# A change to a kernel

A Trainium2 kernel in raw Bass. Each change is traced through the code before it is run; then its result is given, and at the end why.

## The inputs

From the reference program:

~~~python
kernel_name = 'mk_recurrent_d4_jaxref_r8_51d1ce'
~~~

The reference program's inputs, by name, type and shape:

~~~text
L0_attn_x: float32 [16, 256, 128]
L0_attn_mask: bool [256, 256]
L0_attn_Wq: float32 [128, 128]
L0_attn_Wk: float32 [128, 128]
L0_attn_Wv: float32 [128, 128]
L0_attn_Wout: float32 [128, 128]
L0_ffn_Win: float32 [128, 64]
L0_ffn_bin_: float32 [64]
L0_ffn_W1: float32 [64, 16]
L0_ffn_b1: float32 [64, 16]
L0_ffn_W2: float32 [64, 16]
L0_ffn_b2: float32 [64]
L0_ffn_Wout: float32 [64, 128]
L0_ffn_bout: float32 [128]
L1_attn_W_q: float32 [128, 128]
L1_attn_b_q: float32 [128]
L1_attn_W_k: float32 [128, 128]
L1_attn_b_k: float32 [128]
L1_attn_W_v: float32 [128, 128]
L1_attn_b_v: float32 [128]
L1_attn_W_o: float32 [128, 128]
L1_attn_b_o: float32 [128]
L1_ffn_Ws: float32 [8, 128]
L1_ffn_bs: float32 [8]
L1_ffn_W1: float32 [8, 128, 128]
L1_ffn_b1: float32 [8, 128]
L1_ffn_W2: float32 [8, 128, 128]
L1_ffn_b2: float32 [8, 128]
L2_attn_ln_g: float32 [128]
L2_attn_ln_b: float32 [128]
L2_attn_W_in: float32 [128, 512]
L2_attn_conv_w: float32 [256, 1, 4]
L2_attn_conv_b: float32 [256]
L2_attn_W_xp: float32 [256, 40]
L2_attn_W_dt: float32 [8, 256]
L2_attn_dt_bias: float32 [256]
L2_attn_A_log: float32 [256, 16]
L2_attn_D_skip: float32 [256]
L2_attn_W_out: float32 [256, 128]
L2_ffn_Wr: float32 [128, 16]
L2_ffn_br: float32 [16]
L2_ffn_W1: float32 [16, 128, 512]
L2_ffn_b1: float32 [16, 512]
L2_ffn_W2: float32 [16, 512, 128]
L2_ffn_b2: float32 [16, 128]
L3_attn_Wq: float32 [128, 128]
L3_attn_bq: float32 [128]
L3_attn_Wk: float32 [128, 128]
L3_attn_bk: float32 [128]
L3_attn_Wv: float32 [128, 128]
L3_attn_bv: float32 [128]
L3_attn_Wg: float32 [128, 1]
L3_attn_bg: float32 [1]
L3_ffn_wqkv: float32 [2, 128, 1536]
L3_ffn_q_scale: float32 [2, 64]
L3_ffn_k_scale: float32 [2, 64]
L3_ffn_wo: float32 [2, 512, 128]
L3_ffn_ln_g: float32 [2, 128]
L3_ffn_ln_b: float32 [2, 128]
L3_ffn_w1: float32 [2, 128, 682]
L3_ffn_b1: float32 [2, 682]
L3_ffn_w2: float32 [2, 341, 128]
L3_ffn_b2: float32 [2, 128]
~~~

## The kernel

This version passes the check below. Parts that the changes do not touch are left out, as marked.

~~~python
import concourse.bass as bass
from concourse import mybir
from contextlib import ExitStack
from collections import namedtuple
import numpy as np
F32 = mybir.dt.float32
BF16 = mybir.dt.bfloat16
ALU = mybir.AluOpType
ACT = mybir.ActivationFunctionType
AX = mybir.AxisListType
D = 128
SEQ = 256
NB = 2
T = NB * SEQ
TT = T // 128
NH, DH = 16, 8
NA, NR = 2, 4
# ... lines 18 to 27 left out
DEPTH, LH, LD, WIN = 2, 8, 64, 64
LI = LH * LD
HIDL = int(D * 4 * 2 / 3)
# ... lines 31 to 35 left out
NORM_SCALE = float(2 ** 16)
# ... lines 37 to 44 left out
CONSTS = [("ident", 128), ("mean", 128), ("centre", 128), ("ones", 128), ("before", 128), ("sumsel", 128), ("bd8", 128), ("bd32", 128),
          ("unpad", NA * 128), ("kmask", 2), ("kadd", 4), ("decrow", SEQ), ("dectok", 2), ("rank8", E1), ("rank16", E2),
          ("dist", 2 * SEQ), ("qcos", SEQ), ("qsin", SEQ), ("kcos", SEQ), ("ksin", SEQ),
          ("window", 4 * 128), ("expert", E2), ("states", 56), ("statesel", 128), ("rowsel", 512), ("tile", TILES), ("full", TOKENS // 128), ("eps", 1), ("one", 1), ("aeps", 1), ("pow", 1), ("lnnorm", 1), ("normlow", 1), ("normhigh", 1)]
W0 = [("q", NA * 128), ("k", NA * 128), ("v", 128), ("out", NA * 128), ("w2", 1024), ("win", 128), ("w1c", 8),
      ("b1c", 8), ("binc", 1), ("w2c", 8), ("woutm", 128), ("b2m", 1), ("bout", 1)]
W1 = [("q", 128), ("kv", 256), ("o", 128), ("bq", 1), ("bkv", 256), ("bo", 1), ("s", E1), ("bs", E1),
      ("w1", E1 * 128), ("b1", E1), ("w2", E1 * 128), ("b2", 128)]
# ... lines 53 to 55 left out
W3F_LAYER = [("qkv", 3 * LI), ("qs", 2), ("ks", 2), ("o", 4 * 128), ("lg", 1), ("lb", 1), ("wa", HIDL), ("wg", HIDL),
       ("ba", 3), ("bgl", 3), ("w2", 3 * 128), ("b2", 1)]
W3F = [(f"{n}{l}", w) for l in range(DEPTH) for n, w in W3F_LAYER]
# ... lines 59 to 69 left out
def semaphores(nc, ctx, names):
    return record(**{n: ctx.enter_context(nc.semaphore(n)) for n in names.split()})
# ... lines 72 to 85 left out
    nc.all_engine_barrier(sem_only=True)
LN_SEMS = "ln_centred ln_square ln_var ln_rstd xn_ready "
GATE_SEMS = "gate_log gate_arg gate_sigmoid "
# ... lines 89 to 94 stand in the diff
def ln_tensor(nc, pe, s, c, src, PB, n=0):
    for h, half in HALVES:
        nc.tensor.matmul(PB[:, h, 0:T // 2], c.centre, src[:, half], start=True, stop=True).then_inc(s.ln_centred, 1)
    for h, half in HALVES:
        pe.wait_ge(s.ln_square, 2 * n + h + 1)
        nc.tensor.matmul(PB[:, 2 + h, 0:T // 2], c.mean, c.lnsq[:, half], start=True, stop=True).then_inc(s.ln_var, 1)
def ln_scalar(nc, act, s, c, PB, link, n=0):
    for h, half in HALVES:
        act.wait_ge(s.ln_centred, 2 * n + h + 1)
        nc.scalar.activation(c.lnsq[:, half], PB[:, h, 0:T // 2], ACT.Square).then_inc(s.ln_square, 1)
    for h, half in HALVES:
        act.wait_ge(s.ln_var, 2 * n + h + 1)
        link(nc.scalar.activation(c.lnr[:, half], PB[:, 2 + h, 0:T // 2], ACT.Ln, bias=c.eps))
        nc.scalar.activation(c.lnr[:, half], c.lnr[:, half], ACT.Exp, scale=-0.5).then_inc(s.ln_rstd, 1)
def ln_vector(nc, dve, s, c, dst, PB, link, n=0):
    for h, half in HALVES:
        dve.wait_ge(s.ln_rstd, 2 * n + h + 1)
        r, u = c.lnr[:, half], c.lnt[:, half]
        link(nc.vector.tensor_tensor(u, r, r, ALU.mult))
        link(nc.vector.scalar_tensor_tensor(out=u, in0=PB[:, 2 + h, 0:T // 2], scalar=c.eps, in1=u, op0=ALU.add, op1=ALU.mult))
        link(nc.vector.scalar_tensor_tensor(out=u, in0=u, scalar=-3.0, in1=r, op0=ALU.add, op1=ALU.mult))
        last = nc.vector.scalar_tensor_tensor(out=dst[:, half], in0=PB[:, h, 0:T // 2], scalar=-0.5, in1=u, op0=ALU.mult, op1=ALU.mult)
    return last
def divide(nc, dst, num, den, recip, tmp, link):
    link(nc.vector.tensor_tensor(tmp, den, recip, ALU.mult))
    link(nc.vector.scalar_tensor_tensor(out=tmp, in0=tmp, scalar=-2.0, in1=recip, op0=ALU.add, op1=ALU.mult))
    return nc.vector.scalar_tensor_tensor(out=dst, in0=num, scalar=-1.0, in1=tmp, op0=ALU.mult, op1=ALU.mult)
def gate_log(nc, s, c, link):
    for h, half in HALVES:
        link(nc.scalar.activation(c.ga[:, half], c.Y[:, half], ACT.Abs))
        link(nc.scalar.activation(c.ga[:, half], c.ga[:, half], ACT.Exp, scale=-1.0))
        nc.scalar.activation(c.ga[:, half], c.ga[:, half], ACT.Ln, bias=c.one).then_inc(s.gate_log, 1)
def gate_exp(nc, act, s, c, n=0):
    for h, half in HALVES:
        act.wait_ge(s.gate_arg, 2 * n + h + 1)
        nc.scalar.activation(c.gb[:, half], c.gb[:, half], ACT.Exp).then_inc(s.gate_sigmoid, 1)
def gate_scalar(nc, act, s, c, link, n=0):
# ... lines 132 to 135 left out
def gate_vector(nc, dve, s, c, link, n=0):
    gate_times(nc, c, link)
    gate_finish(nc, dve, s, c, link, n)
def gate_finish(nc, dve, s, c, link, n=0):
    for h, half in HALVES:
# ... lines 141 to 143 left out
    for h, half in HALVES:
# ... lines 145 to 147 left out
ATT_SEMS = ("scores_ready max_taken turned qm_ready st_ready exp_done weighed_dve weighed_pool q_ready k_ready v_ready q_copied "
            "k0_copied k1_copied v_copied ctx_ready ctx_copied den_ready den_logged recip_ready z_ready att_ready att_done ")
# ... lines 150 to 167 left out
def att_tensor(nc, pe, s, c, w, b, PB, w_out, masked, beside=None):
    VT, MXP = c.VT, c.MXP
# ... lines 170 to 183 left out
    def turn_max(n):
        pe.wait_ge(s.max_taken, 2 * n + 2)
        if n >= 3:
            pe.wait_ge(s.ctx_copied, (n - 1) // 2)
# ... lines 188 to 208 left out
    def values(j):
        a, sq = divmod(j, NB)
        if masked:
            pe.wait_ge(s.weighed_dve, NR + 2 * j + 1)
            pe.wait_ge(s.weighed_pool, (NR - 1) * (2 * j + 1))
        else:
            pe.wait_ge(s.exp_done, 2 * NR * (j + 1))
# ... lines 216 to 222 left out
    def totals(a):
        pe.wait_ge(s.ctx_copied, 2 * (a + 1))
# ... lines 225 to 244 left out
    for a in range(NA):
        pe.wait_ge(s.z_ready, a + 1)
        if a == 0:
            pe.wait_ge(s.exp_done, NR * BATCHES)
        last = nc.tensor.matmul(PB[:, 4, :], w_out[:, a * 128:(a + 1) * 128], b.Z[:, a, :], start=a == 0, stop=a == NA - 1)
    last.then_inc(s.att_ready, 1)
def copy_query(nc, act, s, b, PB, a, bias):
    act.wait_ge(s.q_ready, a + 1)
    nc.scalar.activation(b.QP[:, a, :], PB[:, 5 * a, :], ACT.Identity, scale=float(DH) ** -0.5,
                         bias=0.0 if bias is None else bias[:, a:a + 1]).then_inc(s.q_copied, 1)
def copy_keys_scalar(nc, act, s, c, b, PB, kadd):
    act.wait_ge(s.k_ready, 2)
    for i in range(2):
        nc.scalar.activation(b.KP[:, 1, i, :], PB[:, 6, :], ACT.Identity, scale=c.kmask[:, i:i + 1],
                             bias=kadd[:, 2 + i:3 + i]).then_inc(s.k1_copied, 1)
# ... lines 260 to 264 left out
def copy_values(nc, dve, s, c, w, PB, masked):
    dve.wait_ge(s.v_ready, 1)
    for i in range(2):
        dst = c.VT[:, :, i::2, DH * i:DH * i + DH]
        src = PB[:, 4, :].rearrange("p (t h i d) -> p i t h d", t=TT, i=2, d=DH)[:, i]
        if masked:
            bias = w.bv.rearrange("p (h i d) -> p i h d", i=2, d=DH)[:, i].unsqueeze(1).broadcast_to([128, TT, NH // 2, DH])
# ... lines 272 to 275 left out
def att_scalar(nc, act, s, c, b, PB, link, beside=None):
    def exps(u):
        act.wait_ge(s.st_ready, u + 1)
        if u >= PSLOTS:
            act.wait_ge(s.ctx_ready, (u - PSLOTS) // (2 * NR) + 1)
        nc.scalar.activation(b.PT[:, u % PSLOTS].rearrange("p k q -> p (k q)"), PB[:, 4 + u % STBANKS, :],
                             ACT.Exp).then_inc(s.exp_done, 1)
    def copy_context(j):
        act.wait_ge(s.ctx_ready, j + 1)
        nc.scalar.activation(b.OS[:, j // NB, j % NB * SEQ:(j % NB + 1) * SEQ], PB[:, 7, 0:SEQ], ACT.Copy).then_inc(s.ctx_copied, 1)
    def invert(a):
        act.wait_ge(s.den_ready, a + 1)
        nc.scalar.activation(b.LG[:], PB[:, a, :], ACT.Ln).then_inc(s.den_logged, 1)
        act.wait_ge(s.den_logged, a + 1)
        nc.scalar.activation(b.RG[:, a, :], b.LG[:], ACT.Exp, scale=-1.0).then_inc(s.recip_ready, 1)
# ... lines 291 to 307 left out
def att_vector(nc, dve, s, c, b, PB, link, masked, before=None, beside=None):
    def take_max(n):
        dve.wait_ge(s.scores_ready, n + 1)
        dst = c.MXP[:, n % 2].rearrange("p t (r c) -> p r t c", c=32)
# ... lines 312 to 315 left out
    def add_max(n):
# ... lines 317 to 320 left out
        if n >= 2:
            dve.wait_ge(s.st_ready, NR * (n - 1))
# ... lines 323 to 351 left out
def layer0(nc, c, w, PB):
    with ExitStack() as ctx:
        s = semaphores(nc, ctx, L0_SEMS)
        b = att_buffers(nc, ctx, "l0", H=[8, T])
        with nc.Block() as block:
# ... lines 357 to 381 left out
            def _(act):
# ... lines 383 to 385 left out
                def hidden_layer(part):
                    for i in ((0, 2), (4, 6), ())[part]:
                        act.wait_ge(s.hid_vector, 4)
                        nc.scalar.activation(b.H[:, i, :], PB[:, 2, :], ACT.Relu, scale=w.w1c[:, i:i + 1],
                                             bias=w.b1c[:, i:i + 1]).then_inc(s.hid_scalar, 1)
# ... lines 391 to 397 left out
            def _(dve):
# ... lines 399 to 402 left out
                ln_vector(nc, dve, s, c, c.XN[:], PB, link).then_inc(s.xn_ready, 1)
# ... lines 404 to 423 left out
def layer1(nc, c, w, r, it, x, x_mid, s_mid, PB):
    with ExitStack() as ctx:
        s = semaphores(nc, ctx, L1_SEMS)
# ... lines 427 to 429 left out
        with nc.Block() as block:
            @block.tensor
            def _(pe):
# ... lines 433 to 494 left out
                nc.tensor.matmul(PB[:, 3, :], w.b2[0:E1, :], b.OT[0:E1, :], start=False, stop=True).then_inc(s.ffn_ready, 1)
# ... lines 496 to 500 left out
            def _(act):
# ... lines 502 to 505 left out
                nc.scalar.activation(b.EX[:], b.LO[:], ACT.Exp).then_inc(s.route_exp, 1)
                act.wait_ge(s.q_ready, 1)
                nc.scalar.activation(b.QF[:], PB[:, 1, :], ACT.Relu, bias=w.bq).then_inc(s.qf_relu, 1)
# ... lines 509 to 512 left out
                nc.scalar.activation(b.RG[:], b.LG[:], ACT.Exp, scale=-1.0).then_inc(s.recip_ready, 1)
                for e in range(E1):
# ... lines 515 to 517 left out
                    nc.scalar.activation(b.H[:, e % 2, :], PB[:, 4 + e % 2, :], ACT.Relu, bias=w.b1[:, e:e + 1]).then_inc(s.hid_done, 1)
            @block.vector
            def _(dve):
                link = Link(dve, s.dve_link)
                ln_vector(nc, dve, s, c, c.XN[:], PB, link).then_inc(s.xn_ready, 1)
# ... lines 523 to 545 left out
                nc.vector.tensor_copy(b.PX[:], b.SM[:].unsqueeze(2).broadcast_to([128, TT, 128])).then_inc(s.pmax_ready, 1)
# ... lines 547 to 581 left out
            def _(pool):
                nc.gpsimd.memset(b.KV[:, :, 256:257].rearrange("p t o -> p (t o)"), 1.0).then_inc(s.ones_set, 1)
                pool.wait_ge(s.qf_relu, 1)
                nc.gpsimd.tensor_tensor(b.QF[:].rearrange("p (s n) -> p s n", n=SEQ), b.QF[:].rearrange("p (s n) -> p s n", n=SEQ),
                                        c.decrow.unsqueeze(1).broadcast_to([128, NB, SEQ]), ALU.mult).then_inc(s.qf_ready, 1)
        clear(nc, s)
def place_tokens(nc, c, r, soft, tiles, x_mid, s_mid, y_mid):
    with ExitStack() as ctx:
        s = record(**semaphores(nc, ctx, "dve_link places_ready padded")._asdict(), scattered=soft.soft0)
# ... lines 591 to 619 left out
def layer2_route(nc, c, w, r, soft, x_mid, s_mid, y_mid, xn_mid, xs_mid, PB):
    with ExitStack() as ctx:
        s = record(**semaphores(nc, ctx, ROUTE_SEMS)._asdict(), scattered0=soft.soft0, scattered1=soft.soft1)
# ... lines 623 to 628 left out
        loaded, saved, scattered = (s.loaded0, s.loaded1), (s.saved0, s.saved1), (s.scattered0, s.scattered1)
# ... lines 630 to 632 left out
        with nc.Block() as block:
            @block.sync
            def _(sp):
                def load(i):
                    sp.dma_start(b.YI[:, i % 2], y_mid[i * T:(i + 1) * T, :].rearrange("(t p) d -> p t d", p=128)).then_inc(loaded[i % 2], 16)
# ... lines 638 to 835 left out
def layer2_mix(nc, c, w, wf, r, xn_mid, s_mid, xs_mid, ys_mid, PB):
    with ExitStack() as ctx:
# ... lines 838 to 843 left out
        seq = lambda x: x.rearrange("p (s t) -> p s t", t=SEQ)
# ... lines 845 to 852 left out
        with nc.Block() as block:
# ... lines 854 to 894 left out
            def _(pe):
                def head(k, step):
# ... lines 897 to 907 left out
                    elif step == 3 or step == 4:
# ... lines 909 to 913 left out
                        nc.tensor.matmul(seq(PB[:, LANE, :]), w.win[:, (2 + h) * 128:(3 + h) * 128], XS, start=True, stop=True).then_inc(s.xz_ready, 1)
# ... lines 915 to 1041 left out
            def _(act):
                link = Link(act, s.act_link)
                act.preload_act_table_set(EXP_LN)
                def head(k, step):
# ... lines 1046 to 1049 left out
                    elif step == 1:
# ... lines 1051 to 1053 left out
                        nc.scalar.activation(c.lnt[:], c.lnr[:], ACT.Square).then_inc(s.ln_rstd, 1)
# ... lines 1055 to 1060 left out
                    elif step == 5 or step == 6:
# ... lines 1062 to 1066 left out
                        nc.scalar.activation(b.XC[:, p, h, :], PB[:, LANE, :], ACT.Identity, bias=w.cb[:, h:h + 1]).then_inc(s.x_copied, 1)
# ... lines 1068 to 1076 left out
                    elif step == 9 or step == 10:
                        h = step - 9
                        act.wait_ge(s.dt_ready, 2 * k + h + 1)
                        nc.scalar.activation(b.DL[:, p, h, :], PB[:, LANE, :], ACT.Identity, bias=w.dtb[:, h:h + 1]).then_inc(s.dt_raw, 1)
                        if h:
# ... lines 1082 to 1084 left out
                            nc.scalar.activation(b.UU[:], b.EE[:], ACT.Identity, bias=c.one).then_inc(s.dt_u, 1)
# ... lines 1086 to 1090 left out
                    elif step == 12:
                        act.preload_act_table_set(LN)
                        act.wait_ge(s.dt_error, k + 1)
                        nc.scalar.activation(b.UU[:], b.UU[:], ACT.Ln).then_inc(s.dt_log, 1)
# ... lines 1095 to 1113 left out
                def tile_hidden(j):
                    act.wait_ge(s.hid_ready, j + 1)
                    for i in range(4):
                        nc.scalar.activation(b.H[:, i, :], PB[:, WORK, i * 128:(i + 1) * 128], ACT.Relu,
                                             bias=b.WB[:, j % 2, B1 + i:B1 + i + 1]).then_inc(s.hid_done, 1)
# ... lines 1119 to 1140 left out
            def _(dve):
                link = Link(dve, s.dve_link)
                def head(k, step):
                    p = k % 2
                    if step == 2:
                        dve.wait_ge(s.ln_rstd, k + 1)
# ... lines 1147 to 1188 left out
                nc.vector.tensor_tensor(taps, taps, w.win[:, 0:DI].unsqueeze(1).broadcast_to([128, TAPS, DI]), ALU.mult).then_inc(s.taps_ready, 1)
# ... lines 1190 to 1235 left out
def load_gated(nc, sp, c, chunk, x_mid, s_mid, loaded):
    sp.dma_start(c.SI0[:], s_mid[bass.ts(chunk, 128), :]).then_inc(loaded, 16)
    sp.dma_start(c.X1[:], x_mid[bass.ts(chunk, 128), :]).then_inc(loaded, 16)
# ... lines 1239 to 1244 left out
def layer3_attention(nc, c, w, r, it, x_mid, s_mid, PB):
    with ExitStack() as ctx:
        s = semaphores(nc, ctx, L3_SEMS)
# ... lines 1248 to 1263 left out
        with nc.Block() as block:
# ... lines 1265 to 1288 left out
            def _(act):
# ... lines 1290 to 1298 left out
                nc.scalar.activation(b.GU[:], b.GU[:], ACT.Ln, bias=c.one).then_inc(s.gate_exp, 1)
# ... lines 1300 to 1303 left out
                nc.scalar.activation(b.GI[:], b.GU[:, T:T + TT], ACT.Exp).then_inc(s.gi_ready, 1)
                link(nc.scalar.activation(b.GJ[:], b.GU[:, 0:T], ACT.Exp))
                nc.scalar.activation(b.PJ[:], b.GJ[:], ACT.Exp, scale=-float(np.log(SEQ - 2)), bias=c.pow).then_inc(s.gi_ready, 1)
# ... lines 1307 to 1309 left out
            def _(dve):
                link = Link(dve, s.dve_link)
                nc.vector.tensor_tensor(b.YM[:], c.YG[:], r.gate[:, :, bass.ts(it, TT)].unsqueeze(3).broadcast_to([128, 2, TT, 128]),
                                        ALU.mult).then_inc(s.dve_link, 1)
                link.n += 1
                dve.wait_ge(s.dve_link, link.n)
# ... lines 1316 to 1322 left out
                ln_vector(nc, dve, s, c, c.XN[:], PB, link).then_inc(s.xn_ready, 1)
# ... lines 1324 to 1345 left out
            def _(pool):
                link = Link(pool, s.pool_link)
# ... lines 1348 to 1352 left out
                for n in range(1, BATCHES):
                    sq = batch(n)[1]
                    for r in range(NR - 1):
                        u = NR * n + r
# ... lines 1357 to 1360 left out
L3F_SEMS = (LN_SEMS + GATE_SEMS + LINKS + "pad_set shift_done raw_ready squared multiplied norm_ready norm_taken rnorm_ready "
            "first_turned second_turned both_ready v_ready v_copied win_ready win_max win_exped win_recip prob_ready probT_ready "
            "probT_copied ctx_ready ctx_copied o_ready x_added hn_ready gate_in_ready gelu_done val_ready hid_ready "
            "out_ready layer_done x_done xT_ready x_copied x_stored places_copied ")
NW = SEQ // WIN
SCORES = 4
SCORE_BANKS = (0, 1, 5, 7)
NT = LI // 128
FT = [(0, 128), (128, 128), (256, HIDL - 256)]
def layer3_ffn(nc, c, ws, r, soft, it, out, ys_mid, PB):
    with ExitStack() as ctx:
        s = record(**semaphores(nc, ctx, L3F_SEMS)._asdict(), gathered=soft.soft0)
        b = buffers(nc, ctx, "l3f", HS=[NB, SEQ], HN=[T], SQ=[2, 2, T], CS=[2, 4, T], NR=[2, T], RN=[2, T],
                    QK=[2 * NT, T], VL=[NB, 3, LI], MX=[NW], MN=[SCORES, NW], SM=[NW], RS=[SCORES, NW], PP=[SCORES, T], PT=[2, T], OF=[NT, T],
                    G=[3, T], HH=[3, T])
        F = c.XN
        U, A, P = 2 * NT, NT * NB, NT
        VALUES = ((0, 1), (2, 3), (4,), (5,))
        with nc.Block() as block:
            @block.tensor
            def _(pe):
                for l in range(DEPTH):
# ... lines 1383 to 1389 stand in the diff
                                if i >= 2:
                                    pe.wait_ge(s.multiplied, u0 + u - 3)
                                nc.tensor.matmul(PB[:, 2 * (i % 2) + half, :], w.qkv[:, u * 128:(u + 1) * 128], hs, start=True, stop=True).then_inc(s.raw_ready, 1)
                            for u in VALUES[i]:
                                sq, o = divmod(u, 3)
                                if u >= 2:
                                    pe.wait_ge(s.v_copied, NB * 3 * l + u - 1)
# ... lines 1397 to 1409 stand in the diff
                            for win in range(NW):
                                for e in range(2):
                                    for h in range(2):
# ... lines 1413 to 1415 left out
                                        nc.tensor.matmul(PB[LD * h:LD * h + LD, SCORE_BANKS[(m + e) % SCORES], win * 128:win * 128 + 2 * WIN],
                                                         b.QK[r:r + 32, 4 * g + half, q0:q0 + WIN], b.QK[r:r + 32, 4 * g + 2 + half, k0:k0 + 2 * WIN],
# ... lines 1418 to 1421 left out
                    for m in range(A + 4):
                        if m < A and m % 2 == 0:
                            if m == 0:
                                pe.wait_ge(s.multiplied, u0 + U - 2)
                            if m == 2:
                                pe.wait_ge(s.norm_taken, l * P + P)
                                pe.wait_ge(s.v_copied, NB * 3 * (l + 1))
                            if m % 4 == 0:
                                pe.wait_ge(s.both_ready, l * P + 2 * (m // 4) + 2)
# ... lines 1431 to 1436 stand in the diff
                                pe.wait_ge(s.multiplied, u0 + U)
                            pe.wait_ge(s.prob_ready, a0 + v + 1)
# ... lines 1439 to 1445 left out
                        if 0 <= v < A:
                            hp, sq = 2 * (v // 4) + v % 2, v // 2 % 2
                            if sq == 0 and hp >= 2:
                                pe.wait_ge(s.ctx_copied, l * NT + hp - 1)
                            pe.wait_ge(s.probT_copied, a0 + v + 1)
                            k = 4 + 2 * (hp % 2)
                            for win in range(NW):
                                for h in range(2):
                                    f0 = (2 * hp + h) * LD
                                    o0 = sq * SEQ + win * WIN
                                    last = nc.tensor.matmul(PB[LD * h:LD * h + LD, k, o0:o0 + WIN], b.VL[:, sq, max(win - 1, 0), f0:f0 + LD],
                                                            b.PT[:, v % 2, win * 128 + h * WIN:win * 128 + h * WIN + WIN],
                                                            start=True, stop=True, tile_position=(0, LD * h))
# ... lines 1459 to 1476 stand in the diff
                    last = nc.tensor.transpose(PB[:, 1, t * 128:(t + 1) * 128], c.X[:, t * 128:(t + 1) * 128], c.ident)
                last.then_inc(s.xT_ready, 1)
            @block.scalar
            def _(act):
                link = Link(act, s.act_link)
# ... lines 1482 to 1488 stand in the diff
                                act.wait_ge(s.raw_ready, u0 + u + 1)
                                if i >= 2:
                                    act.wait_ge(s.norm_ready, l * P + i - 1)
                                nc.scalar.activation(b.SQ[:, i % 2, half, :], PB[:, 2 * (i % 2) + half, :], ACT.Square).then_inc(s.squared, 1)
                            for u in VALUES[i]:
                                sq, o = divmod(u, 3)
# ... lines 1495 to 1508 stand in the diff
                            act.wait_ge(s.probT_ready, a0 + v + 1)
                            if v >= 2:
                                act.wait_ge(s.ctx_ready, a0 + v - 1)
                            nc.scalar.activation(b.PT[:, v % 2, :], PB[:, 2 + v % 2, :], ACT.Copy).then_inc(s.probT_copied, 1)
                        if m < A:
# ... lines 1514 to 1516 left out
                            for win in range(NW):
                                w0 = slice(win * 128, (win + 1) * 128)
# ... lines 1519 to 1524 stand in the diff
                        nc.scalar.activation(b.G[0:fn, i, :], PB[0:fn, 2 + i, :], ACT.Gelu, bias=w.bgl[0:fn, i:i + 1]).then_inc(s.gelu_done, 1)
                    act.preload_act_table_set(EXP_LN)
                act.wait_ge(s.layer_done, DEPTH)
                gate_scalar(nc, act, s, c, link)
            @block.vector
            def _(dve):
                link = Link(dve, s.dve_link)
                def shift():
                    nc.vector.tensor_copy(b.HS[0:64, :, :], F[0:64, :].rearrange("p (s t) -> p s t", t=SEQ))
                    nc.vector.tensor_copy(b.HS[64:128, :, 1:SEQ],
# ... lines 1535 to 1546 stand in the diff
                                scale = (w.ks if i % 2 else w.qs)[:, half:half + 1]
                                dve.wait_ge(s.squared, u0 + 2 * i + half + 1)
                                if i >= 2:
                                    dve.wait_ge(s.both_ready, l * P + i - 1)
                                for j, table in enumerate((cos, sin)):
# ... lines 1552 to 1564 stand in the diff
                            hp = 2 * (v // 4) + v % 2
                            dve.wait_ge(s.ctx_ready, a0 + v + 1)
                            nc.vector.tensor_copy(b.OF[:, hp, :], PB[:, 4 + 2 * (hp % 2), :]).then_inc(s.ctx_copied, 1)
                        if m < A:
                            dve.wait_ge(s.win_ready, a0 + m + 1)
                            link(nc.vector.tensor_reduce(b.MX[:], PB[:, SCORE_BANKS[m % SCORES], :].rearrange("p (w k) -> p w k", k=128),
# ... lines 1571 to 1576 stand in the diff
                            link(nc.vector.tensor_reduce(b.SM[:], b.PP[:, v % SCORES, :].rearrange("p (w k) -> p w k", k=128), AX.X, ALU.add))
# ... lines 1578 to 1596 stand in the diff
                dve.sem_inc(s.x_done, 1)
                dve.wait_ge(s.xT_ready, 1)
                nc.vector.tensor_copy(b.G[:, 0, :], PB[:, 1, :]).then_inc(s.x_copied, 1)
# ... lines 1600 to 1606 left out
            def _(pool):
                nc.gpsimd.memset(b.HS[64:128, :, 0:1], 0.0).then_inc(s.pad_set, 1)
                pool.wait_ge(s.pad_set, 1)
# ... lines 1610 to 1616 stand in the diff
                            nc.gpsimd.tensor_tensor(b.CS[:, i % 2, 2, :], b.CS[:, i % 2, 2, :], b.CS[:, i % 2, 1, :], ALU.add).then_inc(s.second_turned, 1)
                    for m in range(A):
                        pool.wait_ge(s.win_recip, l * A + m + 1)
                        pp = b.PP[:, m % SCORES, :].rearrange("p (w k) -> p w k", k=128)
                        nc.gpsimd.tensor_tensor(pp, pp, b.RS[:, m % SCORES, :].unsqueeze(2).broadcast_to([128, NW, 128]),
# ... lines 1622 to 1627 left out
def network(nc, x, consts, w0, w1, w2, w2f, w3, w3f, out):
    tokens = out.shape[0]
    chunks = tokens // T
    with ExitStack() as ctx:
        def sb(name, parts):
            return ctx.enter_context(nc.sbuf_tensor(name, [128, columns(parts)[1]], F32))
        pieces = [("consts", CONSTS, consts), ("w2s", W2, w2), ("w3s", W3, w3), ("w3fs", W3F, w3f)]
# ... lines 1635 to 1638 left out
        per_layer = columns(W3F)[1] // DEPTH
        ws = [view(tiles["w3fs"][:, l * per_layer:(l + 1) * per_layer], W3F_LAYER) for l in range(DEPTH)]
# ... lines 1641 to 1645 left out
        PB = ctx.enter_context(nc.psum_tensor("PB", [128, 8, 512], F32))
# ... lines 1647 to 1651 left out
        soft = semaphores(nc, ctx, "soft0 soft1")
        def whole(name, *shape):
            return ctx.enter_context(nc.sbuf_tensor(name, [128, *shape], mybir.dt.int32))
        r2 = record(idx=whole("idx2", 2, tokens // 128 + TT), places=whole("places2", 2, TT), bank=whole("bank2", TILES),
                    row=whole("row2", TILES), **buffers(nc, ctx, "r2", gate=[2, tokens // 128 + TT], base=[TT + 1, E2])._asdict())
        with ExitStack() as first:
            for n, parts, _ in early:
# ... lines 1659 to 1665 stand in the diff
                        sp.dma_start(c.XI0[:], x[0:T, :].rearrange("(t p) d -> p t d", p=128)).then_inc(s.x_loaded, 16)
                        for n, _, src in pieces + early:
                            sp.dma_start(tiles[n][:], src).then_inc(s.loaded, 16)
                        sp.wait_ge(s.x_loaded, 16)
                    @block.scalar
                    def _(act):
                        act.wait_ge(s.loaded, 16 * len(pieces + early))
                        nc.scalar.activation(c.aneg[:], v2.alog, ACT.Exp).then_inc(s.exped, 1)
# ... lines 1674 to 1679 stand in the diff
                        nc.tensor.matmul(PB[:, 0, 0:1], v0.woutm[0:64, :], v0.b2m[0:64, :], start=False, stop=True).then_inc(s.folded, 1)
                    @block.vector
                    def _(dve):
                        link = Link(dve, s.dve_link)
                        dve.wait_ge(s.loaded, 16 * len(pieces + early))
                        w2 = v0.w2.rearrange("p (i d) -> p i d", d=128)
                        nc.vector.tensor_tensor(w2, w2, v0.w2c.unsqueeze(2).broadcast_to([128, 8, 128]), ALU.mult)
                        nc.vector.scalar_tensor_tensor(out=v0.b1c, in0=v0.w1c, scalar=v0.binc, in1=v0.b1c, op0=ALU.mult, op1=ALU.add).then_inc(s.fold_ready, 1)
                        dve.wait_ge(s.fold_ready, 1)
                        nc.vector.tensor_scalar(c.nb1[:], v0.b1c, -1.0, None, ALU.mult)
                        dve.wait_ge(s.folded, 1)
                        nc.vector.tensor_tensor(v0.bout, v0.bout, PB[:, 0, 0:1], ALU.add)
# ... lines 1692 to 1697 stand in the diff
                    def _(pool):
                        link = Link(pool, s.pool_link)
                        link(nc.gpsimd.memset(c.VT[:], 0.0))
# ... lines 1701 to 1719 left out
        with ExitStack() as io:
            s = record(**semaphores(nc, io, "first_loaded places_copied")._asdict(), gathered=soft.soft0)
# ... lines 1722 to 1733 left out
        with nc.Fori(0, chunks) as it:
            layer3_attention(nc, c, v3, r2, it, x_mid, s_mid, PB)
            layer3_ffn(nc, c, ws, r2, soft, it, out, ys_mid, PB)
def constants():
# ... lines 1738 to 1743 left out
    k["before"] = p[:, None] < p[None, :]
# ... lines 1745 to 1748 left out
    k["bd32"] = p[:, None] // 32 == p[None, :] // 32
# ... lines 1750 to 1763 left out
    half = np.arange(0, LD, 2, dtype=f)
# ... lines 1765 to 1768 left out
    scale = base[None, :] ** ((t - SEQ // 2) / f(WIN // 2))[:, None]
# ... lines 1770 to 1806 left out
def layouts(i):
# ... lines 1808 to 1812 left out
    w0 = dict(q=head_pairs(i["L0_attn_Wq"]), k=head_pairs(i["L0_attn_Wk"]), v=i["L0_attn_Wv"], out=out0,
              win=np.concatenate([i["L0_ffn_Win"], i["L0_ffn_Win"]], 1),
              w2=np.tile(twice(i["L0_ffn_Wout"]), (1, 8)),
# ... lines 1816 to 1823 left out
    w2 = dict(g=i["L2_attn_ln_g"][:, None], b=i["L2_attn_ln_b"][:, None], win=i["L2_attn_W_in"],
# ... lines 1825 to 1827 left out
    b2 = np.zeros((E2, 128, D), np.float32)
# ... lines 1829 to 1867 left out
~~~

## The check

Each version is built for the chip and then run in the instruction-level simulator with its race detector on. The run must end, and the outputs must be finite and agree with the reference within bounds. A version can fail by a data race, a semaphore race, a deadlock, NaN or inf, wrong values, a read of memory that it has not written, or a refusal by the build. The simulator fills memory that was never written with NaN and refuses most reads of bytes that still belong to an earlier tile. The race detector takes semaphore waits and drains, with what follows from them, as order. Queue order serves between TensorE's matmuls and transposes, except in the row-tile case below; on another engine it does not order a compute instruction's write after an earlier compute instruction's read, whatever the distance. It also counts as data races, when nothing orders them, two engines on one PSUM bank and 32-partition quadrant, reads included; two matmuls from different row tiles of one tiling mode into one bank and quadrant; and two Pool instructions in which different Q7 cores both read or both write the same 16 partitions, the cores being counted from each operand's start partition. A wait on an engine's compute instruction covers its earlier compute instructions. Most reads of SBUF or PSUM bytes last written under another tensor's name are refused, padding included.

## Change 1, to the kernel above

~~~diff
--- before.py
+++ after.py
@@ -89,6 +89,7 @@
 LINKS = "act_link dve_link pool_link "
 HALVES = [(h, slice(h * T // 2, (h + 1) * T // 2)) for h in range(2)]
 WARM = 8
+LATE = 10
 def keep_warm(nc, c, PB, count=WARM):
     for _ in range(count):
         nc.tensor.matmul(PB[:, 7, :], c.identb, c.windowb, start=True, stop=True)
@@ -1383,7 +1384,16 @@
                     w, u0, a0 = ws[l], l * U, l * A
                     pe.wait_ge(s.shift_done, 2 * l + 1)
                     hs = b.HS[:].rearrange("p s t -> p (s t)")
-                    for i in range(P + 1):
+                    def norm(v):
+                        if v == 1 and l:
+                            pe.wait_ge(s.layer_done, l)
+                        if v >= 2:
+                            pe.wait_ge(s.norm_taken, l * P + v - 1)
+                        for half in range(2):
+                            pe.wait_ge(s.squared, u0 + 2 * v + half + 1)
+                            last = nc.tensor.matmul(PB[:, 4 + v % 2, :], c.bd32, b.SQ[:, v % 2, half, :], start=half == 0, stop=half == 1)
+                        last.then_inc(s.norm_ready, 1)
+                    for i in range(P):
                         if i < P:
                             for half in range(2):
                                 u = 2 * i + half
@@ -1397,13 +1407,7 @@
                                 t0 = sq * SEQ + o * WIN
                                 nc.tensor.matmul(PB[:, 6 + u % 2, :], hs[:, t0:t0 + 128], w.qkv[:, 2 * LI:3 * LI], start=True, stop=True).then_inc(s.v_ready, 1)
                         if i:
-                            v = i - 1
-                            if v >= 2:
-                                pe.wait_ge(s.norm_taken, l * P + v - 1)
-                            for half in range(2):
-                                pe.wait_ge(s.squared, u0 + 2 * v + half + 1)
-                                last = nc.tensor.matmul(PB[:, 4 + v % 2, :], c.bd32, b.SQ[:, v % 2, half, :], start=half == 0, stop=half == 1)
-                            last.then_inc(s.norm_ready, 1)
+                            norm(i - 1)
                     def scores(m):
                         g, sq = m // 4, m // 2 % 2
                         for half in range(2):
@@ -1431,6 +1435,8 @@
                             if m >= SCORES:
                                 pe.wait_ge(s.win_exped, a0 + m - SCORES + 2)
                             scores(m)
+                            if m == 0:
+                                norm(P - 1)
                         v = m - 3
                         if 0 <= v < A:
                             if v == 0:
@@ -1459,18 +1465,20 @@
                             last.then_inc(s.ctx_ready, 1)
                     for t in range(NT):
                         pe.wait_ge(s.ctx_copied, l * NT + t + 1)
-                        last = nc.tensor.matmul(PB[:, 2, :], w.o[:, t * 128:(t + 1) * 128], b.OF[:, t, :], start=t == 0, stop=t == NT - 1)
+                        last = nc.tensor.matmul(PB[:, 6, :], w.o[:, t * 128:(t + 1) * 128], b.OF[:, t, :], start=t == 0, stop=t == NT - 1)
                     last.then_inc(s.o_ready, 1)
                     pe.wait_ge(s.shift_done, 2 * l + 2)
                     ln_tensor(nc, pe, s, c, hs, PB, l)
                     keep_warm(nc, c, PB)
+                    pe.wait_ge(s.ln_rstd, 2 * l + 2)
+                    keep_warm(nc, c, PB, LATE)
                     pe.wait_ge(s.hn_ready, l + 1)
                     for i, (f0, fn) in enumerate(FT):
                         nc.tensor.matmul(PB[0:fn, 2 + i, :], w.wg[:, f0:f0 + fn], b.HN[:], start=True, stop=True).then_inc(s.gate_in_ready, 1)
                         nc.tensor.matmul(PB[0:fn, 5 + i, :], w.wa[:, f0:f0 + fn], b.HN[:], start=True, stop=True).then_inc(s.val_ready, 1)
                     for i, (f0, fn) in enumerate(FT):
                         pe.wait_ge(s.hid_ready, 3 * l + i + 1)
-                        last = nc.tensor.matmul(PB[:, 0, :], w.w2[0:fn, i * 128:(i + 1) * 128], b.HH[0:fn, i, :], start=i == 0, stop=i == 2)
+                        last = nc.tensor.matmul(PB[:, 5, :], w.w2[0:fn, i * 128:(i + 1) * 128], b.HH[0:fn, i, :], start=i == 0, stop=i == 2)
                     last.then_inc(s.out_ready, 1)
                 pe.wait_ge(s.x_done, 1)
                 for t in range(TT):
@@ -1482,7 +1490,15 @@
                 act.preload_act_table_set(EXP_LN)
                 for l in range(DEPTH):
                     w, u0, a0 = ws[l], l * U, l * A
-                    for i in range(P + 1):
+                    def inverse(v):
+                        act.wait_ge(s.norm_ready, l * P + v + 1)
+                        nc.scalar.activation(b.NR[:, v % 2, :], PB[:, 4 + v % 2, :], ACT.Relu, bias=c.normlow).then_inc(s.norm_taken, 1)
+                        act.wait_ge(s.norm_taken, l * P + v + 1)
+                        link(nc.scalar.activation(b.NR[:, v % 2, :], b.NR[:, v % 2, :], ACT.Ln, scale=NORM_SCALE, bias=c.normhigh))
+                        if v >= 2:
+                            act.wait_ge(s.both_ready, l * P + v - 1)
+                        nc.scalar.activation(b.RN[:, v % 2, :], b.NR[:, v % 2, :], ACT.Exp, scale=-0.5, bias=c.lnnorm).then_inc(s.rnorm_ready, 1)
+                    for i in range(P):
                         if i < P:
                             for half in range(2):
                                 u = 2 * i + half
@@ -1495,14 +1511,7 @@
                                 act.wait_ge(s.v_ready, NB * 3 * l + u + 1)
                                 nc.scalar.activation(b.VL[:, sq, o, :], PB[:, 6 + u % 2, :], ACT.Copy).then_inc(s.v_copied, 1)
                         if i:
-                            v = i - 1
-                            act.wait_ge(s.norm_ready, l * P + v + 1)
-                            nc.scalar.activation(b.NR[:, v % 2, :], PB[:, 4 + v % 2, :], ACT.Relu, bias=c.normlow).then_inc(s.norm_taken, 1)
-                            act.wait_ge(s.norm_taken, l * P + v + 1)
-                            link(nc.scalar.activation(b.NR[:, v % 2, :], b.NR[:, v % 2, :], ACT.Ln, scale=NORM_SCALE, bias=c.normhigh))
-                            if v >= 2:
-                                act.wait_ge(s.both_ready, l * P + v - 1)
-                            nc.scalar.activation(b.RN[:, v % 2, :], b.NR[:, v % 2, :], ACT.Exp, scale=-0.5, bias=c.lnnorm).then_inc(s.rnorm_ready, 1)
+                            inverse(i - 1)
                     for m in range(A + 4):
                         v = m - 4
                         if v >= 0:
@@ -1519,6 +1528,8 @@
                                 last = nc.scalar.activation(b.PP[:, m % SCORES, w0], PB[:, SCORE_BANKS[m % SCORES], w0], ACT.Exp,
                                                             scale=8.0, bias=b.MN[:, m % SCORES, win:win + 1])
                             last.then_inc(s.win_exped, 1)
+                        if m == 0:
+                            inverse(P - 1)
                     ln_scalar(nc, act, s, c, PB, link, l)
                     for i, (f0, fn) in enumerate(FT):
                         act.wait_ge(s.gate_in_ready, 3 * l + i + 1)
@@ -1535,12 +1546,19 @@
                                           F[64:128, :].rearrange("p (s t) -> p s t", t=SEQ)[:, :, 0:SEQ - 1]).then_inc(s.shift_done, 1)
                 dve.wait_ge(s.pad_set, 1)
                 two = lambda x: x.unsqueeze(1).broadcast_to([128, NB, SEQ])
+                seq = lambda x: x.rearrange("p (s t) -> p s t", t=SEQ)
                 for l in range(DEPTH):
                     w, u0, a0 = ws[l], l * U, l * A
-                    shift()
-                    dve.wait_ge(s.shift_done, 2 * l + 1)
-                    seq = lambda x: x.rearrange("p (s t) -> p s t", t=SEQ)
-                    for i in range(P + 1):
+                    if l == 0:
+                        shift()
+                        dve.wait_ge(s.shift_done, 1)
+                    def normalised(v):
+                        dve.wait_ge(s.first_turned, l * P + v + 1)
+                        dve.wait_ge(s.rnorm_ready, l * P + v + 1)
+                        dve.wait_ge(s.second_turned, l * P + v + 1)
+                        nc.vector.tensor_tensor(b.QK[:, 2 * v:2 * v + 2, :], b.CS[:, v % 2, 0:3:2, :], b.RN[:, v % 2, :].unsqueeze(1).broadcast_to([128, 2, T]),
+                                                ALU.mult).then_inc(s.both_ready, 1)
+                    for i in range(P):
                         if i < P:
                             cos, sin = (c.kcos, c.ksin) if i % 2 else (c.qcos, c.qsin)
                             for half in range(2):
@@ -1552,13 +1570,8 @@
                                     last = nc.vector.scalar_tensor_tensor(out=seq(b.CS[:, i % 2, 2 * half + j, :]), in0=seq(PB[:, 2 * (i % 2) + half, :]),
                                                                           scalar=scale, in1=two(table), op0=ALU.mult, op1=ALU.mult)
                                 last.then_inc(s.multiplied, 1)
-                        if i:
-                            v = i - 1
-                            dve.wait_ge(s.first_turned, l * P + v + 1)
-                            dve.wait_ge(s.rnorm_ready, l * P + v + 1)
-                            dve.wait_ge(s.second_turned, l * P + v + 1)
-                            nc.vector.tensor_tensor(b.QK[:, 2 * v:2 * v + 2, :], b.CS[:, v % 2, 0:3:2, :], b.RN[:, v % 2, :].unsqueeze(1).broadcast_to([128, 2, T]),
-                                                    ALU.mult).then_inc(s.both_ready, 1)
+                        if i == 1 or i == 2:
+                            normalised(i - 1)
                     for m in range(A + 5):
                         v = m - 5
                         if 0 <= v and v // 2 % 2:
@@ -1571,6 +1584,8 @@
                                                          AX.X, ALU.max))
                             nc.vector.tensor_scalar(b.MN[:, m % SCORES, :], b.MX[:], -8.0, None, ALU.mult).then_inc(s.win_max, 1)
                             dve.wait_ge(s.win_max, a0 + m + 1)
+                            if m < 2:
+                                normalised(P - 2 + m)
                         v = m - 1
                         if 0 <= v < A:
                             dve.wait_ge(s.win_exped, a0 + v + 1)
@@ -1578,19 +1593,25 @@
                             nc.vector.reciprocal(b.RS[:, v % SCORES, :], b.SM[:]).then_inc(s.win_recip, 1)
                             dve.wait_ge(s.win_recip, a0 + v + 1)
                     dve.wait_ge(s.o_ready, l + 1)
-                    link(nc.vector.tensor_tensor(F[:], F[:], PB[:, 2, :], ALU.add))
-                    shift()
+                    now, before = (lambda x: seq(x[0:64, :])), (lambda x: seq(x[64:128, :])[:, :, 0:SEQ - 1])
+                    nc.vector.tensor_tensor(b.HS[0:64, :, :], now(F), now(PB[:, 6, :]), ALU.add)
+                    nc.vector.tensor_tensor(b.HS[64:128, :, 1:SEQ], before(F), before(PB[:, 6, :]), ALU.add).then_inc(s.shift_done, 1)
                     dve.wait_ge(s.shift_done, 2 * l + 2)
-                    link(ln_vector(nc, dve, s, c, b.HN[:], PB, link, l))
-                    nc.vector.tensor_scalar(b.HN[:], b.HN[:], w.lg, w.lb, ALU.mult, ALU.add).then_inc(s.hn_ready, 1)
+                    link(nc.vector.tensor_tensor(F[:], F[:], PB[:, 6, :], ALU.add))
+                    ln_vector(nc, dve, s, c, b.HN[:], PB, link, l).then_inc(s.hn_ready, 1)
                     for i, (f0, fn) in enumerate(FT):
                         dve.wait_ge(s.gelu_done, 3 * l + i + 1)
                         dve.wait_ge(s.val_ready, 3 * l + i + 1)
                         nc.vector.scalar_tensor_tensor(out=b.HH[0:fn, i, :], in0=PB[0:fn, 5 + i, :], scalar=w.ba[0:fn, i:i + 1],
                                                        in1=b.G[0:fn, i, :], op0=ALU.add, op1=ALU.mult).then_inc(s.hid_ready, 1)
                     dve.wait_ge(s.out_ready, l + 1)
+                    if l < DEPTH - 1:
+                        nc.vector.scalar_tensor_tensor(out=b.HS[0:64, :, :], in0=now(PB[:, 5, :]), scalar=w.b2[0:64], in1=now(F), op0=ALU.add, op1=ALU.add)
+                        nc.vector.scalar_tensor_tensor(out=b.HS[64:128, :, 1:SEQ], in0=before(PB[:, 5, :]), scalar=w.b2[64:128], in1=before(F),
+                                                       op0=ALU.add, op1=ALU.add).then_inc(s.shift_done, 1)
+                        dve.wait_ge(s.shift_done, 2 * l + 3)
                     dst = F if l < DEPTH - 1 else c.Y
-                    nc.vector.scalar_tensor_tensor(out=dst[:], in0=PB[:, 0, :], scalar=w.b2, in1=F[:],
+                    nc.vector.scalar_tensor_tensor(out=dst[:], in0=PB[:, 5, :], scalar=w.b2, in1=F[:],
                                                    op0=ALU.add, op1=ALU.add).then_inc(s.layer_done, 1)
                     dve.wait_ge(s.layer_done, l + 1)
                 gate_vector(nc, dve, s, c, link)
@@ -1610,7 +1631,7 @@
                 nc.gpsimd.tensor_copy(r.places[:], r.idx[:, :, bass.ts(it + 1, TT)]).then_inc(s.places_copied, 1)
                 for l in range(DEPTH):
                     u0 = l * U
-                    for i in range(P + 1):
+                    for i in range(P):
                         if i < P:
                             pool.wait_ge(s.multiplied, u0 + 2 * i + 2)
                             nc.gpsimd.tensor_tensor(b.CS[:, i % 2, 0, :], b.CS[:, i % 2, 0, :], b.CS[:, i % 2, 3, :], ALU.subtract).then_inc(s.first_turned, 1)
@@ -1659,7 +1680,7 @@
                 tiles[n] = first.enter_context(nc.sbuf_tensor(n, [128, columns(parts)[1]], F32))
             v0, v1 = view(tiles["w0s"], W0), view(tiles["w1s"], W1)
             with ExitStack() as pro:
-                s = semaphores(nc, pro, "x_loaded loaded exped folded fold_ready dve_link pool_link")
+                s = semaphores(nc, pro, "x_loaded loaded exped folded shifts_ready fold_ready dve_link pool_link")
                 with nc.Block() as block:
                     @block.sync
                     def _(sp):
@@ -1674,6 +1695,11 @@
                     @block.tensor
                     def _(pe):
                         pe.wait_ge(s.loaded, 16 * len(pieces + early))
+                        for l in range(DEPTH):
+                            for i, (f0, fn) in enumerate(FT):
+                                nc.tensor.matmul(PB[0:fn, 1, 6 * l + i:6 * l + i + 1], ws[l].wa[:, f0:f0 + fn], ws[l].lb, start=True, stop=True)
+                                last = nc.tensor.matmul(PB[0:fn, 1, 6 * l + 3 + i:6 * l + 4 + i], ws[l].wg[:, f0:f0 + fn], ws[l].lb, start=True, stop=True)
+                        last.then_inc(s.shifts_ready, 1)
                         pe.wait_ge(s.fold_ready, 1)
                         for n, i in enumerate((1, 3, 5, 7)):
                             nc.tensor.matmul(PB[:, 0, 0:1], v0.w2[:, i * 128:(i + 1) * 128], v0.b1c[:, i:i + 1], start=n == 0, stop=False)
@@ -1692,6 +1718,13 @@
                         dve.wait_ge(s.exped, 1)
                         nc.vector.tensor_scalar(c.aneg[:], c.aneg[:], -1.0, None, ALU.mult)
                         nc.vector.tensor_scalar(c.bqs[:], v3.bq, float(DH) ** -0.5, None, ALU.mult)
+                        dve.wait_ge(s.shifts_ready, 1)
+                        for l in range(DEPTH):
+                            for i, (f0, fn) in enumerate(FT):
+                                nc.vector.tensor_tensor(ws[l].ba[0:fn, i:i + 1], ws[l].ba[0:fn, i:i + 1], PB[0:fn, 1, 6 * l + i:6 * l + i + 1], ALU.add)
+                                nc.vector.tensor_tensor(ws[l].bgl[0:fn, i:i + 1], ws[l].bgl[0:fn, i:i + 1], PB[0:fn, 1, 6 * l + 3 + i:6 * l + 4 + i], ALU.add)
+                            nc.vector.tensor_scalar(ws[l].wa, ws[l].wa, ws[l].lg, None, ALU.mult)
+                            nc.vector.tensor_scalar(ws[l].wg, ws[l].wg, ws[l].lg, None, ALU.mult)
                         nc.vector.tensor_copy(c.identb, c.ident)
                         nc.vector.tensor_copy(c.windowb, c.window)
                     @block.gpsimd
~~~

### Trace

1. Hunks in order.
- `LATE = 10`: warm-up count.
- PE `norm(v)`: banks 4 + v%2, SQ, with a new wait on layer_done. The loop shrinks to `range(P)`, and norm(3) moves after scores(0).
- O projection: bank 2 becomes bank 6. A second keep_warm writes bank 7. The FFN output moves from bank 0 to bank 5.
- ACT `inverse(v)`: same body, last call moved after the m=0 exps.
- DVE: `shift()` only at l=0. `normalised` runs at i=1,2 and then at m=0,1. HS is computed from F plus bank 6, later from F plus bank 5 plus b2. The affine on HN is removed.
- Pool: loop bound only.
- Prologue: semaphore shifts_ready, PE matmuls into bank 1 columns 0..11, DVE folds of ba, bgl, wa and wg.

2. Constants: T=512, NB=2, LI=512, NT=4, P=4, A=8, U=8, DEPTH=2, SCORE_BANKS=(0,1,5,7).

3. Does norm(1) at l=1 overwrite the previous layer's output in bank 5? That output is read by the two HS instructions and then by the one writing `dst`, which increments layer_done to 1. norm(1) first does `pe.wait_ge(s.layer_done, l)`, so the reads are complete. norm(0) uses bank 4, last read by Gelu i=2. HH for i=2 waits on gelu_done, and PE waited for hid_ready 3 before the last output matmul. Both are ordered.

4. Can the moved norm(3) deadlock? For l=0, scores(0) needs multiplied 6 and both_ready 2. DVE gives both_ready 1 at i=1 and 2 at i=2. DVE multiply i=2 wants both_ready 1, and i=3 wants 2; both are already issued on its queue. PE scores(0) gives win_ready, DVE gives win_max 1, and ACT exps m=0 then runs inverse(3), which needs norm_ready 4. PE issues norm(3) right after scores(0), with norm_taken 2 and squared 8 available from ACT's i loop. DVE normalised(2) needs rnorm_ready 3, given by inverse(2) inside ACT's i=3 trip. normalised(3) at m=1 needs rnorm_ready 4, given after exps m=0. scores(2) waits for norm_taken 4 and scores(4) for both_ready 4. No circle appears in the printed waits; parts of the ACT and PE loops are left out.

5. Bank clash of norm(3), bank 5, with scores: scores(0) writes banks 0 and 1. Bank 5 is first used as a score bank at m=2, behind `pe.wait_ge(s.norm_taken, l * P + P)`. That line closes it.

6. The shift_done counts: l=0 start gives 1, after the O projection 2, at l=0's end 3, then 4 in l=1. PE waits for 1, 2, 3 and 4. The HS pad column at partitions 64:128 is untouched by `1:SEQ`. The write of F after the HS reads of F sits behind `dve.wait_ge(s.shift_done, 2 * l + 2)`.

7. Does the HS rewrite at the end of l=0 meet PE reads of HS? The centring matmuls are followed by out_ready on the same PE queue, and the Trainium skill's TensorE page says that matmuls complete in program order. DVE waits for out_ready first. Ordered.

8. O projection in bank 6. Who holds bank 6 before it? Context matmuls write `k = 4 + 2 * (hp % 2)`, so hp=1 and hp=3 both live in bank 6. With `hp = 2 * (v // 4) + v % 2`, v=5 and v=7 give hp=3, sequence halves 0 and 1. DVE reads it with `nc.vector.tensor_copy(b.OF[:, hp, :], PB[:, 4 + 2 * (hp % 2), :])` at v=7, after ctx_ready a0+8, raising ctx_copied to l*4+4.

9. What must the first O matmul wait for? Right after v=7's `last.then_inc(s.ctx_ready, 1)`, the loop does, for t=0, `pe.wait_ge(s.ctx_copied, l * NT + t + 1)`, that is 1 at l=0. Copies arrive in the order hp=0 (v=2), 1 (v=3), 2 (v=6), 3 (v=7). The v=5 context had already waited for ctx_copied l*4+2. So t=0 and t=1 pass immediately, and t=2 needs 3. Only t=3 waits for 4, the copy of hp=3.

10. Hence t=0 with `start=True` writes all of `PB[:, 6, :]` while DVE's read of hp=3 from bank 6 is still to come or running. DVE cannot begin before ctx_ready 8, which PE raises with the matmul immediately ahead of t=0. No printed wait lies between those PE instructions that depends on the hp=3 copy, and the diff shows this stretch contiguously. The write is unordered with the read, on the same bank and all quadrants. The PSUM page also names a TensorE write beside a VectorE read of one bank and quadrant as a collision.

11. Was the old placement free of this? Bank 2 held transposed probabilities, and PE had waited for their probT_copied before the matching context matmul, so starting on ctx_copied 1 was harmless there. The move to bank 6 removes that property. Values would also suffer: OF of hp=3 would hold partial O sums.

12. Remaining places. Bank 6 as O is read by the HS adds and the F add. The value matmul i=1 writes bank 6 only after hn_ready, after those reads. Late keep_warm in bank 7 precedes the value matmul i=2 on the same queue, and its last foreign readers are the score consumers, already passed. ln_rstd reaches 2l+2 from ln_scalar, so that wait is met.

13. Prologue: columns 0..11 of bank 1 are written by PE, and DVE reads them after shifts_ready. wa and wg are scaled only after that wait, hence after PE has read them. PE's later folding uses bank 0. The biases use unscaled weights times lb, and the scaled weights then carry lg, which is algebraically the former affine. Operands are legal: fp32, with one PSUM input per DVE instruction.

14. Weighing: the single fault found is the O matmul t=0 (also t=1 and t=2) into bank 6 against the DVE copy of the hp=3 context. It needs no unlucky schedule, since nothing printed orders the pair. No earlier stopping fault appeared in the prologue or the norm pipeline. The forecast is a data race in layer3_ffn at l=0, reported before any value comparison.

Verdict before the run: it fails with a data race (chance of passing: 4 in 100).

### Result

The version failed with a data race.

~~~text
PsumBankConflict: PSUM bank conflict (core 0): DVE READ(PB) and the earlier PE WRITE(PB) both use PSUM bank 6, partitions 0-31, and nothing orders them: the earlier instruction is PE instruction #5003 and engine DVE is only synchronized with PE instructions through #5000.
Prior Instruction I-13562 :  PE Matmult wait:S[ctx_copied]>=3 out=[dt.float32@PB_set+3072:[[4096, 128], [1, 512]]] in=[dt.float32@l3f_OF_set+1024:[[2048, 128], [1, 512]], dt.float32@w3fs_set+1796:[[6254, 128], [1, 128]]] start_tensor_calc=False stop_tensor_calc=False tile_size=(128, 128) tile_position=(0, 0) 
Current Instruction I-14403 : DVE TensorCopy wait:S[ctx_ready]>=8 out=[dt.float32@l3f_OF_set+1536:[[2048, 128], [1, 512]]] in=[dt.float32@PB_set+3072:[[4096, 128], [1, 512]]]  update:S[ctx_copied]++1
~~~

## Trying a fix

Steps 9 and 10 found this: the earlier PE write to bank 6, waiting only for ctx_copied 3, is O matmul t=2; the DVE TensorCopy after ctx_ready 8 drains hp=3. All O matmuls need ctx_copied l * NT + NT; this keeps bank 6 clear of LN banks 0-3.

~~~diff
--- before.py
+++ after.py
@@ -1465,5 +1465,5 @@
                             last.then_inc(s.ctx_ready, 1)
                     for t in range(NT):
-                        pe.wait_ge(s.ctx_copied, l * NT + t + 1)
+                        pe.wait_ge(s.ctx_copied, l * NT + NT)
                         last = nc.tensor.matmul(PB[:, 6, :], w.o[:, t * 128:(t + 1) * 128], b.OF[:, t, :], start=t == 0, stop=t == NT - 1)
                     last.then_inc(s.o_ready, 1)
~~~

The t=0 matmul now follows all four context copies, so no O write can meet the hp=3 read or alter its values. The eighth context matmul is already queued when PE waits, and DVE needs only it for the last copy, so count 4 (8 at l=1) is reachable. The residual risk is a fault hidden behind this one, in the late LN, the bank 5 output or the second layer; recounting their printed waits shows none. Chance of passing: 88 in 100.

The patched version passed the check.

The pass confirms that the wait cures the race between the O projection and the hp=3 copy; the patched version was not run on a chip. Only t=0 needs the new count, as the rest follow on PE's queue. Given up is the overlap of t=0 to 2 with that copy, unavoidable while bank 6 is the target. "DVE needs only it" is too narrow: DVE's earlier queued waits also come first, but none of them needs an O matmul of the same layer. No hunk was tested alone.

## Why change 1 failed

The deciding rule is that a TensorE write and a VectorE read of one PSUM bank and quadrant must be ordered, whichever data they concern; the wait on the input copy `OF` does not free the output bank. In the kernel before the change, bank 2 held transposed probabilities, and PE waited for `probT_copied` before the matching context matmul. The PSUM page of the Trainium skill gives error 1004 and wrong data for overlapping accesses, so a chip is exposed too.

The trace in hindsight. The forecast was right. Steps 8 to 10 decided it, and they hold. Step 11's "would hold partial O sums" is one possible outcome and was not run; the run stopped at the conflict.

Step 4 rested partly on left-out lines. The patched version keeps the norm pipeline and the prologue unchanged, so its pass supports the conclusions of steps 3 to 7 and 13 in the simulator. No second fault was named.

To carry over. When an accumulation is moved to another PSUM bank, list the bank's last readers and check that the waits up to the first matmul (`start=True`), not only those up to the last, cover the final read. A per-tile wait that protects the input operand need not protect the output bank.
